# A change to a kernel

A Trainium2 kernel in raw Bass. Each change is traced through the code before it is run; then its result is given, and at the end why.

## The inputs

The reference program's inputs, by name, type and shape:

~~~text
L0_attn_hidden_states: float32 [8, 512, 128]
L0_attn_Wq: float32 [128, 256]
L0_attn_Wk: float32 [128, 256]
L0_attn_Wv: float32 [128, 128]
L0_attn_Wo: float32 [128, 128]
L0_ffn_Wg: float32 [128, 512]
L0_ffn_bg: float32 [512]
L0_ffn_Wu: float32 [128, 512]
L0_ffn_bu: float32 [512]
L0_ffn_Wd: float32 [512, 128]
L0_ffn_bd: float32 [128]
L0_ffn_Wq: float32 [128, 512]
L0_ffn_keys: float32 [4, 64, 2, 64]
L0_ffn_down_embed: float32 [512, 128]
L0_ffn_up_embed: float32 [512, 128]
L1_attn_norm1_w: float32 [128]
L1_attn_norm2_w: float32 [128]
L1_attn_in_proj_w: float32 [128, 512]
L1_attn_in_proj_b: float32 [512]
L1_attn_conv_w: float32 [256, 1, 3]
L1_attn_conv_b: float32 [256]
L1_attn_dt_w: float32 [256, 64]
L1_attn_dt_b: float32 [64]
L1_attn_bp_w: float32 [256, 64]
L1_attn_bp_b: float32 [64]
L1_attn_cp_w: float32 [256, 64]
L1_attn_cp_b: float32 [64]
L1_attn_s2i_w: float32 [64, 256]
L1_attn_s2i_b: float32 [256]
L1_attn_D_param: float32 [256]
L1_attn_out_w: float32 [256, 128]
L1_attn_out_b: float32 [128]
L1_attn_gate_w: float32 [128, 4]
L1_attn_gate_b: float32 [4]
L1_attn_e_w1: float32 [4, 128, 512]
L1_attn_e_b1: float32 [4, 512]
L1_attn_e_w2: float32 [4, 512, 128]
L1_attn_e_b2: float32 [4, 128]
L1_ffn_Wqkv: float32 [6, 128, 3072]
L1_ffn_q_scale: float32 [6, 64]
L1_ffn_k_scale: float32 [6, 64]
L1_ffn_Wo: float32 [6, 1024, 128]
L1_ffn_ln_g: float32 [6, 128]
L1_ffn_ln_b: float32 [6, 128]
L1_ffn_W1: float32 [6, 128, 682]
L1_ffn_b1: float32 [6, 682]
L1_ffn_W2: float32 [6, 341, 128]
L1_ffn_b2: float32 [6, 128]
~~~

## The kernel

This version passes the check below. Parts that the changes do not touch are left out, as marked.

~~~python
from contextlib import ExitStack
import numpy as np
import concourse.bass as bass
from concourse import mybir
from concourse.alu_op_type import AluOpType as ALU
ACT = mybir.ActivationFunctionType
F32 = mybir.dt.float32
F32R = mybir.dt.float32r
BF16 = mybir.dt.bfloat16
AX = mybir.AxisListType
P = 128
SEQS, SEQ = 8, 512
TILE = 128
TILES = SEQ // TILE
DEPTH = 6
HEADS, DH = 16, 64
HALF = DH // 2
WIN = 32
KEYS = 2 * WIN
# ... lines 20 to 23 left out
NORM_MIN = 1e-12
LN_SHIFT = 20
PAIRS = HEADS // 2
SIDES = 2
HS = HEADS // SIDES
PS = HS // 2
NS = SIDES * TILES
JOBS = 8
# ... lines 32 to 48 left out
        self.first = isinstance(layer, int) and layer == 0 and seq == 0
# ... lines 50 to 57 left out
    def up(self):
        self.n += 1
        return self.sem, 1
    def nth(self, n, turn=0):
        if isinstance(turn, Turn):
            value = turn.value(self.per, n + self.primed)
        else:
            value = turn * self.per + (n + self.primed) if self.per else n
        assert not isinstance(value, int) or value > 0
        return self.sem, value
    def last(self, turn=0):
# ... lines 69 to 71 left out
def network(nc, xf, wh_dram, wt_dram, tab_dram, const, depth, seqs):
    with ExitStack() as ctx:
        def sb(name, shape, dt=F32):
            return ctx.enter_context(nc.sbuf_tensor("c_" + name, shape, dt))
        def sig(name, per=0, primed=0):
            return Signal(ctx.enter_context(nc.semaphore("c_" + name)), per, primed)
        ident, ones_mean, ones_head, col = const.ident, const.mean, const.head, const.col
        WH = sb("WH", [P, H_V], F32R)
        WL = sb("WL", [P, H_V], F32R)
        WV = sb("WV", [P, SIDES, VS])
# ... lines 82 to 87 left out
        sq = sb("sq", [P, 2, SEQ])
        lnr = sb("lnr", [P, SEQ])
        tAB = sb("tAB", [P, 2, 2, 2, SEQ])
        F = sb("F", [P, 2, 2, SEQ])
        QK = sb("QK", [P, SIDES, 2, PS, SEQ])
        VO = sb("VO", [P, SIDES, WINDOWS // 2, VR])
        VE = sb("VE", [P, SIDES, WINDOWS // 2 - 1, VR])
        OT = sb("OT", [P, PAIRS, 2, WINDOWS // 2, WIN])
# ... lines 96 to 101 stand in the diff
        csq = sb("csq", [P, SEQ])
        rstd = sb("rstd", [P, SEQ])
        xn = sb("xn", [P, SEQ])
        hh = sb("hh", [P, 3, SEQ])
        stage = sb("stage", [P, 2, SEQ])
        S = ctx.enter_context(nc.psum_tensor("c_S", [P, 2, 2, 512], F32))
        PA = ctx.enter_context(nc.psum_tensor("c_PA", [P, 512], F32))
        PB = ctx.enter_context(nc.psum_tensor("c_PB", [P, 512], F32))
        PC = ctx.enter_context(nc.psum_tensor("c_PC", [P, 512], F32))
        PD = ctx.enter_context(nc.psum_tensor("c_PD", [P, 512], F32))
# ... lines 112 to 114 left out
        wv_in = [sig(f"wv_in{i}") for i in range(SIDES)]
# ... lines 116 to 121 left out
        scales = sig("scales", 1)
        split = sig("split", 2 * PIECES)
        shifted = sig("shifted", 2)
        projected = sig("projected", 2 * JOBS)
        squared = sig("squared", 2 * JOBS)
        prods = sig("prods", 2 * JOBS)
        added = sig("added", JOBS)
        summed = sig("summed", JOBS)
# ... lines 130 to 136 stand in the diff
        ve_in = [sig(f"ve_in{i}", 64) for i in range(4)]
        s_done = sig("s_done", NS)
        maxed = sig("maxed", NS)
        exps = sig("exps", NS)
        rs_ready = sig("rs_ready", NS)
        p_ready = sig("p_ready", NS)
        pt_done = sig("pt_done", NS)
        pt_copied = sig("pt_copied", NS)
        pv_done = sig("pv_done", NS)
        po_copied = sig("po_copied", NS)
# ... lines 147 to 161 left out
        def back(n, d, now, prev):
            return (n - d, now) if n >= d else (n - d + NS, prev)
        def job(n, now, nxt):
            return (n - 2) % NS, nxt if n >= 2 else now
        def job_before(n, now, nxt):
            return (n - 3) % NS, nxt if n >= 3 else now
        def v_unit(n, now, nxt):
            return (n + 3) % NS, nxt if n >= 5 else now
# ... lines 170 to 175 left out
        def turns(eng, step):
            def one(now, nxt, prev, new=None, fresh=False):
                for n in range(NS):
                    step(n, now, nxt, prev, new, fresh)
            def at(l, s):
                return Turn(l, s, seqs)
            for n in range(2, NS):
# ... lines 183 to 191 left out
                one(at(l, s), at(l, s + 1) if s + 1 < seqs else None, at(l, s - 1))
            for n in range(NS):
                step(n, None, None, at(l, seqs - 1), None, False)
        with nc.Block() as block:
            @block.sync
            def _(sp):
                def heads_of(layer):
# ... lines 199 to 205 stand in the diff
                                i, to = HALF * (2 * c + r), 64 * r + HALF * half
                                sp.dma_start(QK[to:to + HALF, side, kind, 2 * sub + c, :], F[i:i + HALF, kind, half, :]).then_inc(perm[j].sem, 16)
                def shift_values(side, part, turn):
                    v = 4 * side + 2 * part
                    sp.wait_ge(*v_put.nth(v + 2, turn))
                    lo, hi = (0, 3) if part == 0 else (3, 7)
                    for r in range(2):
                        a, b = slice(64 * r, 64 * r + WIN), slice(64 * r + WIN, 64 * r + KEYS)
                        sp.dma_start(VE[a, side, lo:hi, :], VO[b, side, lo:hi, :]).then_inc(ve_in[2 * side + part].sem, 16)
                        sp.dma_start(VE[b, side, lo:hi, :], VO[a, side, lo + 1:hi + 1, :]).then_inc(ve_in[2 * side + part].sem, 16)
                def load_piece(k, layer):
                    if k >= 2:
                        sp.wait_ge(*split.nth(2 * (k - 2) + 2, Turn(layer, 0, 1)))
                    sp.dma_start(stage[:, k % 2, :], heads_of(layer)[:, H_QK + 512 * k:H_QK + 512 * k + 512]).then_inc(wh_in[k % 2].sem, 16)
                def load_values(side, layer):
                    sp.dma_start(WV[:, side, :], heads_of(layer)[:, H_V + VS * side:H_V + VS * side + VS]).then_inc(wv_in[side].sem, 16)
                def load_scales(layer):
                    sp.dma_start(WN[:, :], heads_of(layer)[:, H_P:]).then_inc(wp_in.sem, 16)
                def load_tail(layer, lo, hi, done, *free):
                    w = wt_dram[bass.ds(layer, 1)].rearrange("a p c -> (a p) c") if not isinstance(layer, int) else wt_dram[layer]
                    for f in free:
# ... lines 227 to 238 stand in the diff
                            load_piece(0, new)
                            load_piece(1, new)
                        if n == 2:
                            sp.wait_ge(*v_done.nth(4, now))
                            load_values(0, new)
                            load_piece(2, new)
                        if n == 4:
                            load_piece(3, new)
                        if n == 5:
                            sp.wait_ge(*v_done.nth(8, now))
# ... lines 249 to 257 left out
                sp.dma_start(base[:, :, :, :], tab_dram).then_inc(base_in.sem, 16)
                for side in range(SIDES):
                    load_values(side, 0)
# ... lines 261 to 264 left out
                turns(sp, step)
            @block.gpsimd
            def _(pool):
                nc.gpsimd.memset(x1s[:, 0:1], 0.0).then_inc(*zeroed.up())
                def normalise(n, turn):
                    pool.wait_ge(*rs_ready.nth(n + 1, turn))
                    p = Pb[:, n % 2]
                    nc.gpsimd.tensor_tensor(p, p, rs[:, n % 2, :].unsqueeze(2).broadcast_to([P, HS, KEYS]), ALU.mult).then_inc(*p_ready.up())
                def add_squares(j, turn):
                    pool.wait_ge(*squared.nth(2 * j + 2, turn))
                    nc.gpsimd.tensor_tensor(sq[:, 0], sq[:, 0], sq[:, 1], ALU.add).then_inc(*added.up())
                def rotate(j, turn):
# ... lines 277 to 279 left out
                    elif not turn.first:
                        pool.wait_ge(*perm[j - 2 + JOBS].nth(0, turn))
                    nc.gpsimd.tensor_tensor(F[:, j % 2], tAB[:, j % 2, 0], tAB[:, j % 2, 1], ALU.add).then_inc(*rotated.up())
                def step(n, now, nxt, prev, new, fresh):
                    j, tj = job(n, now, nxt)
                    jb, tb = job_before(n, now, nxt)
                    if tb:
                        add_squares(jb, tb)
                    if now:
                        normalise(n, now)
                    if tj:
                        rotate(j, tj)
                turns(pool, step)
            @block.scalar
            def _(act):
                def square(j, half, turn):
                    act.wait_ge(*prods.nth(2 * j + half + 1, turn))
                    if j or not turn.first:
                        act.wait_ge(*(added if half else summed).nth(j, turn))
# ... lines 299 to 316 stand in the diff
                    act.wait_ge(*pv_done.nth(n + 1, turn))
                    if i == 0 and not turn.first:
                        act.wait_ge(*wo_done.nth(PS * side + PS - PAIRS, turn))
                    nc.scalar.activation(OT[:, PS * side:PS * side + PS, :, 2 * i:2 * i + 2, :].rearrange("p c e j q -> p e c (j q)"),
                                         S[:, n % 2, :, 0:PS * KEYS].rearrange("p e (c k) -> p e c k", c=PS), ACT.Copy).then_inc(*po_copied.up())
                def norm_squares(turn):
                    act.wait_ge(*cen_done.nth(1, turn))
                    nc.scalar.activation(csq[:, :], PC[:, :], ACT.Square).then_inc(*csq_ready.up())
                def norm_root(turn):
                    act.wait_ge(*var_done.nth(1, turn))
                    nc.scalar.activation(csq[:, :], S[:, 1, 1, :], ACT.Ln, bias=col["eps5"]).then_inc(*lnv.up())
                    act.wait_ge(*lnv.nth(1, turn))
                    nc.scalar.activation(rstd[:, :], csq[:, :], ACT.Exp, scale=-0.5).then_inc(*rstd_ready.up())
# ... lines 330 to 333 left out
                def gates(turn):
                    act.wait_ge(*g_copied.nth(3, turn))
                    for c, (_, m) in enumerate(FCH):
                        nc.scalar.activation(hh[0:m, c], hh[0:m, c], ACT.Gelu, bias=par("b1", 3 + c)[0:m, :]).then_inc(*gelus.up())
                    nc.scalar.preload_act_table_set("natural_log_exp_and_others")
                def step(n, now, nxt, prev, new, fresh):
                    jb, tb = job_before(n, now, nxt)
                    m, tm = back(n, 1, now, prev)
                    if tb:
                        square(jb, 0, tb)
                        square(jb, 1, tb)
# ... lines 345 to 350 left out
                    if tb:
                        inverse_norm(jb, tb)
# ... lines 353 to 365 left out
            def _(pe):
# ... lines 367 to 372 left out
                def first(j, turn):
# ... lines 374 to 377 left out
                    if j or not turn.first:
                        pe.wait_ge(*squared.nth(2 * j - 1, turn))
                    proj(j, 0, turn, PA)
                def second(j, turn, v, tv):
                    if tv:
                        pe.wait_ge(*v_put.nth(v + 1, tv))
                    elif j:
                        pe.wait_ge(*squared.nth(2 * j, turn))
# ... lines 386 to 394 stand in the diff
                        pe.wait_ge(*squared.nth(2 * j, tj))
                    elif v == 5:
                        pe.wait_ge(*squared.nth(2 * JOBS, turn))
                    if turn.seq == 0 and i == 0:
                        pe.wait_ge(wv_in[side].sem, turn.layer * 16 + 16)
                    at = turn.seq * (SEQ + 1) + i * TILE
                    for a in range(2):
                        for r in range(2):
                            mm = nc.tensor.matmul(PB[64 * r:64 * r + 64, a * VR:(a + 1) * VR], xf[:, at + KEYS * a:at + KEYS * a + KEYS],
                                                  WV[:, side, r * VR:(r + 1) * VR], start=True, stop=True)
                    mm.then_inc(*v_done.up())
                def scores(n, turn):
                    side, i = divmod(n, TILES)
                    if n >= 2 or not turn.first:
                        pe.wait_ge(*po_copied.nth(n - 1, turn))
                    if i == 0:
                        for j in range(4 * side, 4 * side + 4):
                            pe.wait_ge(*perm[j].nth(128, turn))
                    for r in range(2):
                        nc.tensor.matmul(S[:, n % 2, r, 0:PS * KEYS], const.identb, const.mask[i > 0], start=True, stop=False, skip_group_check=True)
                    for c in range(PS):
                        for b in range(4):
                            q0, k0 = i * TILE + WIN * b, keys(4 * i + b)
                            for r in range(2):
                                rows = slice(64 * r, 64 * r + 64)
                                mm = nc.tensor.matmul(S[WIN * b:WIN * b + WIN, n % 2, r, c * KEYS:(c + 1) * KEYS], QK[rows, side, 0, c, q0:q0 + WIN],
                                                      QK[rows, side, 1, c, k0:k0 + KEYS], start=False, stop=c == PS - 1, skip_group_check=True)
                    mm.then_inc(*s_done.up())
                def turn_probs(n, turn):
                    pe.wait_ge(*p_ready.nth(n + 1, turn))
                    for c in range(PS):
                        mm = nc.tensor.transpose(S[:, n % 2, 0, c * TILE:(c + 1) * TILE],
                                                 Pb[:, n % 2, 2 * c:2 * c + 2, :].rearrange("p r k -> p (r k)"), ident)
                    mm.then_inc(*pt_done.up())
                def values(n, turn):
                    side, i = divmod(n, TILES)
                    if i % 2 == 0:
                        pe.wait_ge(*ve_in[2 * side + i // 2].nth(64, turn))
                    pe.wait_ge(*pt_copied.nth(n + 1, turn))
                    pe.nop(nofuse=True)
                    for c in range(PS):
# ... lines 436 to 442 left out
                def out_proj(p, turn):
# ... lines 444 to 446 left out
                    pe.wait_ge(*po_copied.nth(TILES * (p // PS + 1), turn))
# ... lines 448 to 452 left out
                def centre(turn):
                    pe.wait_ge(*x1_ready.nth(2, turn))
                    nc.tensor.matmul(PC[:, :], const.cen, x1s[:, 0:SEQ], start=True, stop=True).then_inc(*cen_done.up())
# ... lines 456 to 481 left out
                def step(n, now, nxt, prev, new, fresh):
                    j, tj = job(n, now, nxt)
                    jb, tb = job_before(n, now, nxt)
# ... lines 485 to 508 left out
                    if tj:
                        second(j, tj, v, tv)
# ... lines 511 to 530 left out
            def _(dve):
                def shift(turn, now):
                    if now and not now.first:
# ... lines 534 to 538 left out
                def products(j, half, turn):
                    kind = j % 2
                    bank, table = (PB, base[:, kind, 0:2]) if half else (PA, base[:, kind, 1:3])
                    if j == 0 and not half and turn.seq == 0:
                        dve.wait_ge(*scales.nth(1, Turn(turn.layer, 0, 1)))
                    dve.wait_ge(*projected.nth(2 * j + half + 1, turn))
                    if j >= 2:
                        dve.wait_ge(*rotated.nth(j - 1, turn))
                    elif not turn.first:
                        dve.wait_ge(*rotated.nth(j - 1, turn))
                    nc.vector.scalar_tensor_tensor(out=tAB[:, kind, half], in0=bank[:, :].unsqueeze(1).broadcast_to([P, 2, SEQ]),
# ... lines 550 to 559 stand in the diff
                    if i == 0 and not turn.first:
                        dve.wait_ge(*pv_done.nth(TILES * side + TILES - NS, turn))
# ... lines 562 to 570 stand in the diff
                        dve.wait_ge(*p_ready.nth(n - 1, turn))
                    nc.vector.reciprocal(rs[:, n % 2], sums[:, n % 2]).then_inc(*rs_ready.up())
                def pt_copy(n, turn):
                    dve.wait_ge(*pt_done.nth(n + 1, turn))
                    if n or not turn.first:
                        dve.wait_ge(*pv_done.nth(n, turn))
                    nc.vector.tensor_copy(PTs[:, :, :].rearrange("p c q -> p (c q)"), S[:, n % 2, 0, :]).then_inc(*pt_copied.up())
                HALVES = ((slice(0, 64), 0), (slice(64, P), 1))
# ... lines 579 to 587 left out
                def scale(turn):
                    dve.wait_ge(*rstd_ready.nth(1, turn))
                    nc.vector.scalar_tensor_tensor(out=xn[:, :], in0=PC[:, :], scalar=par("g"), in1=rstd[:, :],
                                                   op0=ALU.mult, op1=ALU.mult).then_inc(*xnorm.up())
                    dve.wait_ge(*xnorm.nth(1, turn))
                    nc.vector.tensor_scalar(xn[:, :], xn[:, :], par("b"), None, ALU.add).then_inc(*xn_ready.up())
                def hidden(c, turn):
# ... lines 595 to 597 left out
                    nc.vector.scalar_tensor_tensor(out=hh[0:m, c], in0=PC[0:m, :], scalar=par("b1", c)[0:m, :],
                                                   in1=hh[0:m, c], op0=ALU.add, op1=ALU.mult).then_inc(*h_ready.up())
# ... lines 600 to 615 left out
                def step(n, now, nxt, prev, new, fresh):
                    j, tj = job(n, now, nxt)
                    jb, tb = job_before(n, now, nxt)
                    v, tv = v_unit(n, now, nxt)
# ... lines 620 to 625 left out
                    if prev and n == 4:
                        scale(prev)
# ... lines 628 to 630 left out
                        v_copy(v, tv)
                    if tj:
                        products(j, 0, tj)
                    if now:
                        inv_sum(n, now)
                    if prev and n == 6:
                        hidden(0, prev)
                    if prev and n == 7:
# ... lines 639 to 648 stand in the diff
                        shift(nxt, now)
                    if new is not None:
                        for at, k in ((1, 0), (2, 1), (4, 2), (6, 3)):
                            if n == at:
                                divide(k, new)
                for i in range(2):
                    nc.vector.memset(nb[:, i, :], 0.0).then_inc(*layer_done.prime())
                dve.wait_ge(*zeroed.nth(1))
                shift(Turn(0, 0, seqs), None)
# ... lines 658 to 682 left out
BIG = 1e30
# ... lines 684 to 687 left out
def level0(nc, x, w_dram, const, seqs):
    with ExitStack() as ctx:
        def sb(name, shape, dt=F32):
            return ctx.enter_context(nc.sbuf_tensor("a_" + name, shape, dt))
        def sig(name, per=0, primed=0):
            return Signal(ctx.enter_context(nc.semaphore("a_" + name)), per, primed)
        ident, ones_mean, ones_head, col = const.ident, const.mean, const.head, const.col
# ... lines 695 to 732 left out
        PD = 31 * TILES
# ... lines 734 to 740 left out
        centred = sig("centred", 1)
# ... lines 742 to 746 left out
        job = sig("job", 25)
# ... lines 748 to 779 left out
        with nc.Block() as block:
            @block.sync
            def _(sp):
                sp.dma_start(W[:, :], w_dram).then_inc(w_in.sem, 16)
            @block.gpsimd
            def _(pool):
# ... lines 786 to 790 left out
                with pool.Fori(0, seqs) as turn:
                    masked.n = 0
                    for h in range(HEADS):
# ... lines 794 to 796 left out
                        nc.gpsimd.tensor_tensor(a, a, both, ALU.mult).then_inc(*masked.up())
                        nc.gpsimd.tensor_tensor(b, b, both, ALU.mult).then_inc(*masked.up())
                    masked.full()
            @block.scalar
            def _(act):
# ... lines 802 to 806 left out
                def routing(t, turn):
                    act.wait_ge(*dlt_ready.nth(t + 1, turn))
                    nc.scalar.activation(ex8[:, :, :], dlt[:, :, :], ACT.Exp).then_inc(*ex8_ready.up())
# ... lines 810 to 813 left out
                def squares(turn):
                    act.wait_ge(*centred.nth(1, turn))
                    nc.scalar.activation(csq[:, :], cen[:, :], ACT.Square).then_inc(*squared.up())
                def root(turn):
                    act.wait_ge(*var_done.nth(1, turn))
                    nc.scalar.activation(csq[:, :], B[:, 1, :], ACT.Ln, bias=col["eps5"]).then_inc(*lnv.up())
                    act.wait_ge(*lnv.nth(1, turn))
                    nc.scalar.activation(rstd[:, :], csq[:, :], ACT.Exp, scale=-0.5).then_inc(*rstd_ready.up())
                def body(turn, following):
# ... lines 823 to 825 left out
                    for n, i in enumerate(for_act):
                        what, b = jobs[i]
                        act.wait_ge(*job.nth(i + 1, turn))
# ... lines 829 to 839 left out
                    def group_out(g):
                        act.wait_ge(*av_done.nth(4 * g + 4, turn))
                        nc.scalar.activation(U[:, g, :], B[:, 6 + g % 2, :], ACT.Identity, bias=W[:, A_EPS + g:A_EPS + g + 1]).then_inc(*u_ready.up())
                    for h in range(HEADS):
# ... lines 844 to 847 left out
                        nc.scalar.activation(AT[:, h % 2, :], B[:, s:s + 3, :].rearrange("p a b -> p (a b)")[:, 0:SPANS],
                                             ACT.Square, scale=0.25).then_inc(*weighed.up())
# ... lines 850 to 855 left out
                    for c in range(4):
                        act.wait_ge(*gate_done.nth(c + 1, turn))
                        nc.scalar.activation(gs[:, c, :], B[:, c, :], ACT.Silu, bias=W[:, A_BG + c:A_BG + c + 1]).then_inc(*gs_ready.up())
# ... lines 859 to 871 left out
                    nc.scalar.activation(sgate[:, :], B[:, 6, :], ACT.Silu, bias=W[:, A_BD:A_BD + 1]).then_inc(*gate_ready.up())
# ... lines 873 to 880 left out
            def _(pe):
# ... lines 882 to 894 left out
                def body(turn, following):
# ... lines 896 to 899 left out
                    for i, (what, b) in enumerate(jobs):
# ... lines 901 to 917 left out
                        mm.then_inc(*job.up())
# ... lines 919 to 954 left out
                    def up(c):
                        if c >= 2:
                            pe.wait_ge(*h_ready.nth(c - 1, turn))
                        nc.tensor.matmul(B[:, 4 + c % 2, :], W[:, A_U + c * P:A_U + (c + 1) * P], xn[:, :], start=True, stop=True).then_inc(*up_done.up())
# ... lines 959 to 1002 left out
            def _(dve):
                def centre(turn):
                    dve.wait_ge(*mean_done.nth(1, turn))
                    nc.vector.tensor_tensor(cen[:, :], x[:, bass.ds(turn * SEQ, SEQ)], B[:, 0, :], ALU.subtract).then_inc(*centred.up())
                def normal(turn):
                    dve.wait_ge(*rstd_ready.nth(1, turn))
                    nc.vector.tensor_tensor(xn[:, :], cen[:, :], rstd[:, :], ALU.mult).then_inc(*xn_ready.up())
                def route(t, turn):
# ... lines 1011 to 1014 left out
                    nc.vector.tensor_tensor(cand[:, :, :, :], mx_.unsqueeze(3).broadcast_to([P, 4, TOP, TOP]),
                                                    my_.unsqueeze(2).broadcast_to([P, 4, TOP, TOP]), ALU.add).then_inc(*peer.up())
# ... lines 1017 to 1021 left out
                    nc.vector.scalar_tensor_tensor(out=xm[:, :, :], in0=penx[:, :, :], scalar=-BIG, in1=sim[:, t, 0:4, 0:TOP],
                                                           op0=ALU.mult, op1=ALU.add).then_inc(*peer.up())
                    nc.vector.scalar_tensor_tensor(out=ym[:, :, :], in0=peny[:, :, :], scalar=-BIG, in1=sim[:, t, 4:8, :],
                                                           op0=ALU.mult, op1=ALU.add).then_inc(*peer.up())
# ... lines 1026 to 1030 left out
                    nc.vector.tensor_scalar(nmax[:, :], c8[:, :, 0], -1.0, None, ALU.mult).then_inc(*peer.up())
                    dve.wait_ge(*peer.last(turn))
                    nc.vector.tensor_tensor(dlt[:, :, :], c8[:, :, :], nmax[:, :].unsqueeze(2).broadcast_to([P, 4, TOP]), ALU.add).then_inc(*dlt_ready.up())
                    nc.vector.tensor_tensor(D[:, :, :, :], xm[:, :, :].unsqueeze(3).broadcast_to([P, 4, TOP, 64]),
                                                       ym[:, :, :].unsqueeze(2).broadcast_to([P, 4, TOP, 64]), ALU.add).then_inc(*d_ready.up())
                def choose(t, turn):
# ... lines 1037 to 1046 left out
                    nc.vector.tensor_scalar(pacc[:, :], E[:, 0, :], rZ[:, 0:1], None, ALU.mult).then_inc(*peer.up())
                    for h in range(1, 4):
                        dve.wait_ge(*peer.last(turn))
                        nc.vector.scalar_tensor_tensor(out=pacc[:, :], in0=E[:, h, :], scalar=rZ[:, h:h + 1], in1=pacc[:, :],
                                                               op0=ALU.mult, op1=ALU.add).then_inc(*peer.up())
# ... lines 1052 to 1054 left out
                    nc.vector.tensor_scalar(rest[:, :], tot[:, :], -1.0, 4.0, ALU.mult, ALU.add).then_inc(*peer.up())
# ... lines 1056 to 1058 left out
                    nc.vector.tensor_tensor(M[:, t, :], pacc[:, :], sg[:, t, :], ALU.mult).then_inc(*m_ready.up())
                nc.vector.memset(tot[:, :], 0.0).then_inc(*out_done.prime())
                def body(turn, following):
# ... lines 1062 to 1065 left out
                    for n, i in enumerate(for_dve):
                        what, b = jobs[i]
                        if what == "sim":
                            dve.wait_ge(*job.nth(i + 1, turn))
                            nc.vector.tensor_copy(sim[:, b].rearrange("p g k -> p (g k)"), bank(i)).then_inc(*dve_out.up())
                        else:
# ... lines 1072 to 1074 left out
                            nc.vector.scalar_tensor_tensor(out=dst[:, b, :], in0=high[:, a % 2].bitcast(F32), scalar=W[:, low:low + 1],
                                                           in1=bank(i), op0=ALU.mult, op1=ALU.add).then_inc(*dve_out.up())
# ... lines 1077 to 1083 left out
                    def divide(g):
                        dve.wait_ge(*den_done.nth(g + 1, turn))
                        nc.vector.tensor_tensor(U[:, g, :], U[:, g, :], B[:, 7 - g % 2, :], ALU.mult).then_inc(*o_ready.up())
                    def gate(c):
                        dve.wait_ge(*up_done.nth(c + 1, turn))
                        dve.wait_ge(*gs_ready.nth(c + 1, turn))
                        nc.vector.scalar_tensor_tensor(out=hT[:, c, :], in0=B[:, 4 + c % 2, :], scalar=W[:, A_BU + c:A_BU + c + 1],
                                                       in1=gs[:, c, :], op0=ALU.add, op1=ALU.mult).then_inc(*h_ready.up())
# ... lines 1092 to 1108 left out
                    nc.vector.tensor_tensor(rden[:, :], B[:, 7, :], sgate[:, :], ALU.mult).then_inc(*gated.up())
# ... lines 1110 to 1136 left out
def level1(nc, x, xf, s1, w_dram, const, seqs):
    with ExitStack() as ctx:
        def sb(name, shape, dt=F32):
            return ctx.enter_context(nc.sbuf_tensor("b_" + name, shape, dt))
        def sig(name, per=0, primed=0):
            return Signal(ctx.enter_context(nc.semaphore("b_" + name)), per, primed)
        ident, ones_mean, ones_head, col = const.ident, const.mean, const.head, const.col
        T = [P, SEQ]
        W = sb("W", [P, B_END])
        cen, csq, lns, rstd, xn, nr, h1 = (sb(n, T) for n in ("cen", "csq", "lns", "rstd", "xn", "nr", "h1"))
# ... lines 1147 to 1151 left out
        S = [STATES, SEQ]
# ... lines 1153 to 1173 left out
        sums = sig("sums", 6)
# ... lines 1175 to 1205 left out
        with nc.Block() as block:
            @block.sync
            def _(sp):
                sp.dma_start(W[:, :], w_dram).then_inc(w_in.sem, 16)
# ... lines 1210 to 1224 left out
            def _(act):
                nc.scalar.preload_act_table_set("natural_log_exp_and_others")
                act.wait_ge(w_in.sem, 16)
                with act.Fori(0, seqs) as turn:
# ... lines 1229 to 1231 left out
                    def inverse_root(out, ln_out, src, eps, n):
                        act.wait_ge(*sums.nth(n, turn))
                        nc.scalar.activation(ln_out, src, ACT.Ln, bias=eps).then_inc(*lnd.up())
                        act.wait_ge(*lnd.last(turn))
                        nc.scalar.activation(out, ln_out, ACT.Exp, scale=-0.5).then_inc(*inv.up())
# ... lines 1237 to 1243 left out
                    for b in range(2):
                        act.wait_ge(*conv.nth(3 * b + 3, turn))
                        nc.scalar.activation(xm[:, b, :], ca[:, b, :], ACT.Silu, bias=par("convb", b)).then_inc(*xm_ready.up())
                    act.wait_ge(*dbc.nth(1, turn))
                    nc.scalar.activation(dt_[:, :], B[0:STATES, 0, :], ACT.Sigmoid, bias=par("dtb", 0, STATES)).then_inc(*dt_ready.up())
                    for b in range(2):
                        act.wait_ge(*in_done.nth(3 + b, turn))
                        nc.scalar.activation(sgt[:, b, :], B[:, 5 + b, :], ACT.Sigmoid, bias=par("inb", 2 + b)).then_inc(*gates.up())
# ... lines 1252 to 1259 left out
                    nc.scalar.activation(ex[:, :], ls[:, :], ACT.Exp).then_inc(*ex_ready.up())
                    for k in range(NK):
# ... lines 1262 to 1264 left out
                        nc.scalar.activation(gl[:, k % 3, :], B[:, k % 3, :], ACT.Gelu, bias=par("b1", k)).then_inc(*gelus.up())
# ... lines 1266 to 1269 left out
            def _(pe):
                pe.wait_ge(w_in.sem, 16)
                with pe.Fori(0, seqs) as turn:
# ... lines 1273 to 1277 left out
                    nc.tensor.matmul(B[:, 0, :], ones_mean, x[:, bass.ds(turn * SEQ, SEQ)], start=True, stop=True).then_inc(*sums.up())
                    pe.wait_ge(*sq_ready.nth(1, turn))
                    nc.tensor.matmul(B[:, 1, :], ones_mean, csq[:, :], start=True, stop=True).then_inc(*sums.up())
                    pe.wait_ge(*sq_ready.nth(2, turn))
                    nc.tensor.matmul(B[:, 2, :], ones_mean, csq[:, :], start=True, stop=True).then_inc(*sums.up())
# ... lines 1283 to 1291 left out
                    nc.tensor.matmul(B[:, 3, :], mean_s, y[:, :], start=True, stop=True).then_inc(*sums.up())
                    pe.wait_ge(*sq_ready.nth(3, turn))
                    nc.tensor.matmul(B[:, 4, :], mean_s, ysq[:, :], start=True, stop=True).then_inc(*sums.up())
# ... lines 1295 to 1302 left out
                    nc.tensor.matmul(B[:, 0, :], ones_mean, x2sq[:, :], start=True, stop=True).then_inc(*sums.up())
# ... lines 1304 to 1335 left out
            def _(dve):
# ... lines 1337 to 1340 left out
                with dve.Fori(0, seqs) as turn:
# ... lines 1342 to 1345 left out
                    dve.wait_ge(*sums.nth(1, turn))
# ... lines 1347 to 1349 left out
                    TT(xn[:, :], cen[:, :], rstd[:, :], ALU.mult).then_inc(*xn_ready.up())
                    dve.wait_ge(*xn_ready.nth(1, turn))
                    TSC(h1[:, :], xn[:, :], par("n1"), None, ALU.mult).then_inc(*n_ready.up())
                    dve.wait_ge(*n_ready.nth(1, turn))
                    dve.wait_ge(*inv.nth(2, turn))
                    TT(h1[:, :], h1[:, :], nr[:, :], ALU.mult).then_inc(*n_ready.up())
# ... lines 1356 to 1358 left out
                    for b in range(2):
                        dve.wait_ge(*xc_ready.nth(b + 1, turn))
                        TSC(ca[:, b, :], xc[:, b, 2:], par("conv", 3 * b + 2), None, ALU.mult).then_inc(*conv.up())
                        dve.wait_ge(*conv.last(turn))
                        STT(out=cb[:, b, :], in0=xc[:, b, 1:1 + SEQ], scalar=par("conv", 3 * b + 1), in1=ca[:, b, :], op0=ALU.mult, op1=ALU.add).then_inc(*conv.up())
                        dve.wait_ge(*conv.last(turn))
                        STT(out=ca[:, b, :], in0=xc[:, b, 0:SEQ], scalar=par("conv", 3 * b), in1=cb[:, b, :], op0=ALU.mult, op1=ALU.add).then_inc(*conv.up())
                    dve.wait_ge(*dt_ready.nth(1, turn))
                    TSC(omd[:, :], dt_[:, :], -1.0, 1.0, ALU.mult, ALU.add).then_inc(*ssm.up())
                    dve.wait_ge(*dbc.nth(3, turn))
                    STT(out=db[:, :], in0=B[0:STATES, 1, :], scalar=par("bpb", 0, STATES), in1=dt_[:, :], op0=ALU.add, op1=ALU.mult).then_inc(*ssm.up())
                    dve.wait_ge(*ssm.last(turn))
                    nc.vector.tensor_tensor_scan(st[:, :], omd[:, :], db[:, :], 0.0, ALU.mult, ALU.add).then_inc(*ssm.up())
                    dve.wait_ge(*ssm.last(turn))
                    STT(out=y[:, :], in0=B[0:STATES, 2, :], scalar=par("cpb", 0, STATES), in1=st[:, :], op0=ALU.add, op1=ALU.mult).then_inc(*ssm.up())
                    dve.wait_ge(*ssm.last(turn))
                    dve.wait_ge(*sums.nth(4, turn))
# ... lines 1376 to 1378 left out
                    TT(yn[:, :], yc[:, :], yrs[:, :], ALU.mult).then_inc(*ssm.up())
                    for b in range(2):
                        dve.wait_ge(*s2i.nth(b + 1, turn))
                        dve.wait_ge(*gates.nth(b + 1, turn))
                        STT(out=u1[:, b, :], in0=xm[:, b, :], scalar=par("D", b), in1=B[:, 5 + b, :], op0=ALU.mult, op1=ALU.add).then_inc(*u_ready.up())
                        dve.wait_ge(*u_ready.last(turn))
                        STT(out=u2[:, b, :], in0=u1[:, b, :], scalar=par("s2ib", b), in1=sgt[:, b, :], op0=ALU.add, op1=ALU.mult).then_inc(*u_ready.up())
# ... lines 1386 to 1388 left out
                    TSC(h2[:, :], x2[:, :], par("n2"), None, ALU.mult).then_inc(*n_ready.up())
                    dve.wait_ge(*n_ready.nth(3, turn))
                    dve.wait_ge(*inv.nth(4, turn))
                    TT(h2[:, :], h2[:, :], nr2[:, :], ALU.mult).then_inc(*n_ready.up())
# ... lines 1393 to 1396 left out
                    for t in range(TILES):
                        other = lg[:, t * EXPERTS:(t + 1) * EXPERTS].unsqueeze(1).broadcast_to([P, EXPERTS, EXPERTS])
                        own = lg[:, t * EXPERTS:(t + 1) * EXPERTS].unsqueeze(2).broadcast_to([P, EXPERTS, EXPERTS])
# ... lines 1400 to 1405 left out
                    TT(ls[:, :].rearrange("p (t e) -> p t e", t=TILES), lt, mxl[:, :].unsqueeze(2).broadcast_to([P, TILES, EXPERTS]), ALU.subtract).then_inc(*ls_ready.up())
                    flat = lambda a: a.rearrange("p a b -> p (a b)")
                    TT(flat(eq[:, :, :]), flat(eq[:, :, :]), W[:, B_LT:B_LT + TE * EXPERTS], ALU.mult).then_inc(*route.up())
# ... lines 1409 to 1414 left out
                    STT(out=exs[:, :], in0=rank[:, :], scalar=2.0, in1=ex[:, :], op0=ALU.is_lt, op1=ALU.mult).then_inc(*route.up())
# ... lines 1416 to 1420 left out
                    TT(wt[:, :].rearrange("p (t e) -> p t e", t=TILES), exs[:, :].rearrange("p (t e) -> p t e", t=TILES),
                                rz[:, :].unsqueeze(2).broadcast_to([P, TILES, EXPERTS]), ALU.mult).then_inc(*route.up())
# ... lines 1423 to 1427 left out
                    dve.wait_ge(*wb_ready.nth(EXPERTS, turn))
                    for k in range(NK):
                        dve.wait_ge(*gelus.nth(k + 1, turn))
                        if k >= 3:
                            dve.wait_ge(*eo_used.nth(k - 2, turn))
                        TT(hw[:, k % 3, :], gl[:, k % 3, :], wb[:, k // 4, :], ALU.mult).then_inc(*hw_ready.up())
                    dve.wait_ge(*eo_used.nth(NK, turn))
                    TT(s1[:, bass.ds(turn * SEQ, SEQ)], x2[:, :], B[:, 7, :], ALU.add).then_inc(*out_done.up())
# ... lines 1436 to 1442 stand in the diff
    def __init__(self, c32, c16):
        self.ident = c32[:, C_ID:C_ID + P]
        self.mean = c32[:, C_MEAN:C_MEAN + P]
        self.head = c32[:, C_HEAD:C_HEAD + P]
        self.mean64 = c32[0:STATES, C_M64:C_M64 + P]
        self.tri = c32[:, C_TRI:C_TRI + P]
# ... lines 1449 to 1454 stand in the diff
        stored = ctx.enter_context(nc.semaphore("kept"))
        with nc.Block() as block:
            @block.sync
            def _(sp):
                for dram, sbuf in pairs:
                    sp.dma_start(dram, sbuf).then_inc(stored, 16)
                sp.wait_ge(stored, 16 * len(pairs))
def result(nc, x_kept, s1_kept, xf, out_dram, seqs):
    with ExitStack() as ctx:
        def sb(name):
            return ctx.enter_context(nc.sbuf_tensor("d_" + name, [P, seqs * SEQ], F32))
        def sig(name):
            return Signal(ctx.enter_context(nc.semaphore("d_" + name)))
# ... lines 1468 to 1471 left out
        with nc.Block() as block:
# ... lines 1473 to 1479 left out
            def _(dve):
                for i in range(seqs):
                    dve.wait_ge(*gates.nth(2 * i + 2))
                    dve.wait_ge(loads[i], 32)
                    nc.vector.tensor_tensor(g[:, part[i]], g[:, part[i]], s1[:, part[i]], ALU.mult).then_inc(*prod.up())
# ... lines 1485 to 1487 left out
            def _(sp):
                for i in range(seqs):
                    sp.dma_start(s1[:, part[i]], s1_kept[:, part[i]]).then_inc(loads[i], 16)
                    sp.dma_start(x[:, part[i]], x_kept[:, part[i]]).then_inc(loads[i], 16)
                for i in range(seqs):
                    sp.wait_ge(*total.nth(i + 1))
                    sp.dma_start(out_dram[:, part[i]], g[:, part[i]]).then_inc(stored.sem, 16)
                sp.wait_ge(stored.sem, 16 * seqs)
def program(nc, x_dram, wa, wb, wh, wt, tab, c32_dram, out_dram):
    with ExitStack() as ctx:
        def sb(name, shape, dt=F32, at=ctx):
            return at.enter_context(nc.sbuf_tensor(name, shape, dt))
        xf = sb("xf", [P, SEQS * (SEQ + 1)])
        c32 = sb("c32", [P, C_END])
# ... lines 1502 to 1505 left out
        const = Constants(c32, c16)
        with ExitStack() as early:
            x = sb("x", [P, SEQS * SEQ], at=early)
            with nc.Block() as block:
                @block.sync
                def _(sp):
                    sp.dma_start(x[:, :], x_dram).then_inc(loaded, 16)
                    sp.dma_start(c32[:, :], c32_dram).then_inc(loaded, 16)
                    sp.wait_ge(loaded, 32)
# ... lines 1515 to 1567 left out
    before = np.tril(np.ones((EXPERTS, EXPERTS)), -1).reshape(1, -1)
# ... lines 1569 to 1582 left out
def pack_network(d):
    a = {n[7:]: v for n, v in d.items() if n.startswith("L1_ffn_")}
    H = np.zeros((DEPTH, P, H_END), np.float32)
    T = np.zeros((DEPTH, P, T_END), np.float32)
    qkv, n = a["Wqkv"], HEADS * DH
    v = qkv[:, :, 2 * n:].reshape(DEPTH, P, SIDES, PS, 2, DH)
    H[:, :, H_V:H_V + n] = v.transpose(0, 1, 2, 4, 3, 5).reshape(DEPTH, P, n)
    qk = qkv[:, :, 0:2 * n].reshape(DEPTH, P, 2, JOBS // 2, 4, 2, HALF)
    H[:, :, H_QK:H_QK + 2 * n] = qk.transpose(0, 1, 3, 2, 5, 4, 6).reshape(DEPTH, P, 2 * n)
    for i, s in enumerate((a["q_scale"], a["k_scale"])):
        for half in range(2):
            H[:, :, H_P + 2 * i + half] = np.tile(s[:, half * HALF:(half + 1) * HALF], (1, 4))
# ... lines 1595 to 1606 left out
def rotary_tables():
    f = np.float32
    half = np.arange(0, DH, 2, dtype=f)
    inv_freq = f(1.0) / f(10000.0) ** (half / f(DH))
    t = np.arange(SEQ, dtype=f)
    angle = t[:, None] * inv_freq[None, :]
    base = (half + f(0.4 * DH)) / f(1.4 * DH)
    scale = base[None, :] ** ((t - f(SEQ // 2)) / f(WIN // 2))[:, None]
    c, s = np.cos(angle), np.sin(angle)
    q = f(QK_SCALE)
    pairs = ((c * scale * q, s * scale * q), (c / scale, s / scale))
    tables = np.stack([t for c, s in pairs for t in (-s, c, s)]).astype(f)
    return np.tile(tables.transpose(2, 0, 1), (4, 1, 1))
def constants():
    c = np.zeros((P, C_END), np.float32)
    c[:, C_ID:C_ID + P] = np.eye(P)
# ... lines 1623 to 1628 stand in the diff
    i = p % WIN
    inner = (k >= i) & (k <= i + WIN)
    first = np.where(p < WIN, k <= i, inner)
    for n, ok in enumerate((first, inner)):
        c[:, C_MASK + n * PS * KEYS:C_MASK + (n + 1) * PS * KEYS] = np.tile(np.where(ok, 0.0, -BIG), (1, PS))
    for i, v in enumerate(COLS.values()):
        c[:, C_COL + i] = v
    return c
def kernel(**inputs):
    import concourse.bacc as bacc
    from concourse.bass_utils import run_bass_kernel_spmd
    d = {n: np.asarray(v) for n, v in inputs.items()}
# ... lines 1641 to 1653 left out
    for name, a in arrays.items():
        a = np.ascontiguousarray(a)
        given[f"in_{name}"] = a
        args.append(nc.dram_tensor(f"in_{name}", a.shape, mybir.dt.from_np(a.dtype), kind="ExternalInput").ap())
    out = nc.dram_tensor("out", (P, SEQS * SEQ), F32, kind="ExternalOutput").ap()
# ... lines 1659 to 1661 left out
    return np.ascontiguousarray(y.reshape(P, SEQS, SEQ).transpose(1, 2, 0)).reshape(x.shape)
~~~

## The check

Each version is built for the chip and then run in the instruction-level simulator with its race detector on. The run must end, and the outputs must be finite and agree with the reference within bounds. A version can fail by a data race, a semaphore race, a deadlock, NaN or inf, wrong values, a read of memory that it has not written, or a refusal by the build. The simulator fills memory that was never written with NaN and refuses most reads of bytes that still belong to an earlier tile.

## Change 1, to the kernel above

~~~diff
--- before.py
+++ after.py
@@ -96,6 +96,9 @@
         nb = sb("nb", [P, 2, HS])
         sums = sb("sums", [P, 2, HS])
         rs = sb("rs", [P, 2, HS])
+        nr = sb("nr", [P, 2, HS])
+        lq = sb("lq", [P, TILES * 4])
+        rq = sb("rq", [P, SIDES, TILES, HS])
         Pb = sb("Pb", [P, 2, HS, KEYS])
         PTs = sb("PTs", [P, PS, TILE])
         x1s = sb("x1s", [P, 1 + SEQ])
@@ -130,7 +133,9 @@
         logs = sig("logs", JOBS)
         rinvs = sig("rinvs", JOBS)
         rotated = sig("rotated", JOBS)
-        finished = sig("finished", JOBS)
+        finished = sig("finished", JOBS // 2)
+        rq_ready = sig("rq_ready", JOBS // 2)
+        centred = sig("centred", NS)
         perm = [sig(f"perm{j}", 128) for j in range(JOBS)]
         v_done = sig("v_done", NS)
         v_put = sig("v_put", NS)
@@ -199,7 +204,10 @@
                     return wh_dram[bass.ds(layer, 1)].rearrange("a p c -> (a p) c") if not isinstance(layer, int) else wh_dram[layer]
                 def permute(j, turn):
                     side, sub, kind = j // 4, j % 4 // 2, j % 2
-                    sp.wait_ge(*finished.nth(j + 1, turn))
+                    if kind:
+                        sp.wait_ge(*finished.nth(j // 2 + 1, turn))
+                    else:
+                        sp.wait_ge(*rotated.nth(j + 1, turn))
                     for c in range(2):
                         for r in range(2):
                             for half in range(2):
@@ -227,12 +235,15 @@
                         sp.wait_ge(*f)
                     sp.dma_start(WT[:, lo:hi], w[:, lo:hi]).then_inc(done.sem, 16)
                 def step(n, now, nxt, prev, new, fresh):
+                    j, tj = job(n, now, nxt)
                     jb, tb = job_before(n, now, nxt)
                     v, tv = v_unit(n, now, nxt)
                     if v % 2 and tv:
                         shift_values(v // 4, v % 4 // 2, tv)
-                    if tb:
+                    if tb and jb % 2:
                         permute(jb, tb)
+                    if tj and j % 2 == 0:
+                        permute(j, tj)
                     if new is not None:
                         if n == 0:
                             load_scales(new)
@@ -299,18 +310,26 @@
                     nc.scalar.activation(sq[:, half], (PB if half else PA)[:, :], ACT.Square).then_inc(*squared.up())
                 def inverse_norm(j, turn):
                     act.wait_ge(*summed.nth(j + 1, turn))
+                    if j % 2 == 0:
+                        if j or not turn.first:
+                            act.wait_ge(*rq_ready.nth(j // 2, turn))
+                        nc.scalar.activation(lq[:, :], PD[:, 0:TILES * 4], ACT.Ln, bias=col["tiny"], scale=float(2 ** LN_SHIFT)).then_inc(*logs.up())
+                        act.wait_ge(*logs.nth(j + 1, turn))
+                        nc.scalar.activation(lq[:, :], lq[:, :], ACT.Exp, bias=col["shift"], scale=-0.5).then_inc(*rinvs.up())
+                        return
                     nc.scalar.activation(lnr[:, :], PD[:, :], ACT.Ln, bias=col["tiny"], scale=float(2 ** LN_SHIFT)).then_inc(*logs.up())
                     act.wait_ge(*logs.nth(j + 1, turn))
                     nc.scalar.activation(PD[:, :], lnr[:, :], ACT.Exp, bias=col["shift"], scale=-0.5).then_inc(*rinvs.up())
                 def exp(n, turn):
-                    act.wait_ge(*maxed.nth(n + 1, turn))
+                    side, t = divmod(n, TILES)
+                    act.wait_ge(*centred.nth(n + 1, turn))
                     if n >= 2 or not turn.first:
                         act.wait_ge(*pt_done.nth(n - 1, turn))
                         act.wait_ge(*rs_ready.nth(n - 1, turn))
                     for i in range(HS):
                         c, r = i // 2, i % 2
                         e = nc.scalar.activation(Pb[:, n % 2, i, :], S[:, n % 2, r, c * KEYS:(c + 1) * KEYS], ACT.Exp,
-                                                 bias=nb[:, n % 2, r * PS + c:r * PS + c + 1], scale=1.0, accum_out=sums[:, n % 2, i:i + 1])
+                                                 bias=nr[:, n % 2, i:i + 1], scale=rq[:, side, t, i:i + 1], accum_out=sums[:, n % 2, i:i + 1])
                     e.then_inc(*exps.up())
                 def out_copy(n, turn):
                     side, i = divmod(n, TILES)
@@ -386,9 +405,15 @@
                     proj(j, 1, turn, PB)
                 def sumsq(j, turn):
                     pe.wait_ge(*added.nth(j + 1, turn))
-                    if j or not turn.first:
-                        pe.wait_ge(*finished.nth(j, turn))
-                    nc.tensor.matmul(PD[:, :], ones_head, sq[:, 0], start=True, stop=True).then_inc(*summed.up())
+                    if j % 2 == 0:
+                        if j or not turn.first:
+                            pe.wait_ge(*finished.nth(j // 2, turn))
+                        for t in range(TILES):
+                            mm = nc.tensor.matmul(PD[:, 4 * t:4 * t + 4], sq[:, 0, t * TILE:(t + 1) * TILE], const.heads, start=True, stop=True)
+                        mm.then_inc(*summed.up())
+                    else:
+                        pe.wait_ge(*rq_ready.nth(j // 2 + 1, turn))
+                        nc.tensor.matmul(PD[:, :], ones_head, sq[:, 0], start=True, stop=True).then_inc(*summed.up())
                 def v_proj(v, turn, j, tj):
                     side, i = divmod(v, TILES)
                     if tj:
@@ -550,10 +575,15 @@
                                                    scalar=WP[:, 2 * kind + half:2 * kind + half + 1], in1=table, op0=ALU.mult, op1=ALU.mult)\
                         .then_inc(*prods.up())
                 def finish(j, turn):
+                    dve.wait_ge(*rinvs.nth(j + 1, turn))
+                    if j % 2 == 0:
+                        sub = j % 4 // 2
+                        nc.vector.tensor_scalar(rq[:, j // 4, :, 4 * sub:4 * sub + 4], lq[:, :].rearrange("p (t h) -> p t h", t=TILES), 1.0 / NORM_MIN, None, ALU.min)\
+                            .then_inc(*rq_ready.up())
+                        return
                     dve.wait_ge(*rotated.nth(j + 1, turn))
-                    dve.wait_ge(*rinvs.nth(j + 1, turn))
-                    nc.vector.scalar_tensor_tensor(out=F[:, j % 2], in0=PD[:, :].unsqueeze(1).broadcast_to([P, 2, SEQ]), scalar=1.0 / NORM_MIN,
-                                                   in1=F[:, j % 2], op0=ALU.min, op1=ALU.mult).then_inc(*finished.up())
+                    nc.vector.scalar_tensor_tensor(out=F[:, 1], in0=PD[:, :].unsqueeze(1).broadcast_to([P, 2, SEQ]), scalar=1.0 / NORM_MIN,
+                                                   in1=F[:, 1], op0=ALU.min, op1=ALU.mult).then_inc(*finished.up())
                 def v_copy(v, turn):
                     side, i = divmod(v, TILES)
                     dve.wait_ge(*v_done.nth(v + 1, turn))
@@ -562,9 +592,14 @@
                     nc.vector.tensor_copy(VO[:, side, 2 * i:2 * i + 2, :].rearrange("p j c -> p (j c)"), PB[:, :]).then_inc(*v_put.up())
                 def row_max(n, turn):
                     dve.wait_ge(*s_done.nth(n + 1, turn))
-                    nc.vector.tensor_reduce(nb[:, n % 2].rearrange("p (r c) -> p r c", r=2),
+                    side, t = divmod(n, TILES)
+                    nc.vector.tensor_reduce(nb[:, n % 2].rearrange("p (c r) -> p r c", r=2),
                                             S[:, n % 2, :, 0:PS * KEYS].rearrange("p r (c k) -> p r c k", c=PS),
                                             AX.X, ALU.max, negate=True).then_inc(*maxed.up())
+                    dve.wait_ge(*maxed.nth(n + 1, turn))
+                    if t == 0:
+                        dve.wait_ge(*rq_ready.nth(2 * side + 2, turn))
+                    nc.vector.tensor_tensor(nr[:, n % 2], nb[:, n % 2], rq[:, side, t], ALU.mult).then_inc(*centred.up())
                 def inv_sum(n, turn):
                     dve.wait_ge(*exps.nth(n + 1, turn))
                     if n >= 2 or not turn.first:
@@ -639,10 +674,10 @@
                         hidden(2, prev)
                     if tj:
                         products(j, 1, tj)
+                    if tb:
+                        finish(jb, tb)
                     if now:
                         pt_copy(n, now)
-                    if tb:
-                        finish(jb, tb)
                     if prev and n == 7:
                         finish_turn(prev)
                     if nxt and now and n == 0:
@@ -1436,7 +1471,8 @@
                     for q in mine:
                         q.full()
 C_ID, C_MEAN, C_HEAD, C_M64, C_TRI, C_CEN, C_MASK = (i * P for i in range(7))
-C_COL = C_MASK + 2 * PS * KEYS
+C_HOT = C_MASK + 2 * PS * KEYS
+C_COL = C_HOT + 4
 COLS = {"tiny": 2.0 ** -64, "shift": LN_SHIFT / 2 * float(np.log(2.0)), "eps5": 1e-5, "eps6": 1e-6}
 C_END = C_COL + len(COLS)
 class Constants:
@@ -1449,6 +1485,7 @@
         self.col = {n: c32[:, C_COL + i:C_COL + i + 1] for i, n in enumerate(COLS)}
         self.identb = c16[:, 0:P]
         self.cen = c32[:, C_CEN:C_CEN + P]
+        self.heads = c32[:, C_HOT:C_HOT + 4]
         self.mask = [c16[:, P + i * PS * KEYS:P + (i + 1) * PS * KEYS] for i in range(2)]
 def keep(nc, pairs):
     with ExitStack() as ctx:
@@ -1623,6 +1660,7 @@
     c[:, C_MEAN:C_MEAN + P] = 1.0 / P
     c[:, C_HEAD:C_HEAD + P] = np.kron(np.eye(4), np.ones((HALF, HALF)))
     c[:, C_CEN:C_CEN + P] = np.eye(P) - 1.0 / P
+    c[:, C_HOT:C_HOT + 4] = np.arange(P)[:, None] // HALF == np.arange(4)[None, :]
     c[:, C_M64:C_M64 + P] = 1.0 / STATES
     c[:, C_TRI:C_TRI + P] = np.triu(np.ones((P, P)))
     p, k = np.arange(P)[:, None], np.arange(KEYS)[None, :]
~~~

### Trace

1. The diff, hunk by hunk.
 - Buffers: `nr` [P,2,HS], `lq` [P,16], `rq` [P,2,4,8].
 - Signals: `finished` drops to 4 per turn; `rq_ready` (4) and `centred` (8) are new.
 - SP: `permute` of an even job waits `rotated`, and `step` moves it from step j+3 to step j+2. It reads F[:,0] and writes QK kind 0.
 - ACT: `inverse_norm` takes an even path through `lq`; `exp` uses `nr` as bias and `rq` as scale.
 - PE: even `sumsq` is four N=4 matmuls into PD with `const.heads`.
 - DVE: even `finish` writes `rq`; odd `finish` uses F[:,1]; `row_max` adds `nr`; `finish` goes ahead of `pt_copy`.
 - Constants: four columns `C_HOT`, with `C_COL` moved up by four.

2. Constants. `C_COL = C_HOT + 4`, and C_END follows, so c32 grows by four columns. `heads` is [128,4], one-hot by p//32, and `constants` fills it. The tile matmul has lhsT sq[:,0,128 tokens] and rhs heads, so PD[token, 4t+h] is the sum over head h's 32 rows. `ones_head` gives the same sum, replicated. All operands are fp32 and the output is 16 columns of one bank. The values agree.

3. Is the head order right? `permute` sends F rows HALF*(2c+r) to QK pair 2*sub+c at 64r, so the head within a side is 4*sub+2c+r. `rq` is written at 4*sub+h with h=2c+r, and `exp` reads i with c=i//2, r=i%2. `nb` is now viewed "(c r)", so its index is 2c+r too. S partition 32b+q is the token within tile i, the same row as `rq`. The bias is -max·rq and the scale is rq, which equals softmax of the normalised scores; -1e30 times a positive rq still gives 0. The order holds.

4. PD and `lq`, jobs 0 to 2.
 - Job 0: summed=1, Ln into lq (logs 1), Exp (rinvs 1), `finish` gives rq_ready=1.
 - Job 1: PE waits `rq_ready.nth(1)`, so Ln has read PD; summed=2; `finish` gives finished=1.
 - Job 2: PE waits `finished.nth(1)`, and ACT waits `rq_ready.nth(1)` before rewriting lq.
 - Job 6 waits finished 3 and rq_ready 3, and ends at rq_ready=4. Job 7 ends at finished=4. On a later turn, nth(0) is the previous turn's full count.
 These accesses are ordered.

5. Can `rq` be overwritten under `exp`? `finish(0, nxt)` runs at step 3 and writes side 0. It follows `inv_sum(3)`, which waits `exps.nth(4)`, so exp 0 to 3 have read side 0. `finish(4, nxt)` at step 7 follows `inv_sum(7)`. `row_max` at t=0 waits rq_ready 2 or 4, and `centred` carries that to ACT. For `nr[n%2]`, s_done(n) requires po_copied of n-2, which descends from exps of n-2. The tensor_reduce to tensor_tensor dependency has its own `maxed` wait, and the Trainium skill's VectorE page names a semaphore among what removes the stale read in a same-engine read-after-write. All close.

6. Is F[:,0] safe? `permute` of an even job waits `rotated.nth(j+1)`, so the pool's add has landed. A later turn's `rotate` waits perm[j-2+8]; the corresponding wait for j>=2 is among omitted lines 277 to 279. Nothing here depends on `finished`.

7. Can `finish` ahead of `pt_copy` close a cycle? `finish(jb)` needs rinvs, which needs `summed`, which needs PE's `sumsq(jb)`. A cycle would need PE or ACT to do work that depends on pt_copied(n) ahead of it. The PE step order is in omitted lines 485 to 508 and 511 to 530; no cycle follows from the printed lines.

8. Is QK safe now that even jobs permute a step earlier? `permute(0, nxt)` writes QK[:, 0, 0, 0:2, :] over all 512 tokens. `scores(n, now)` for n=0..3 reads QK[rows, 0, 0, c, q0:q0+32]; n=3 reads tokens 384 to 511. No line makes `permute` wait for `s_done`.
 - Before: job 0 was permuted after `finished(0)`, issued by DVE in step 3 behind `inv_sum(3)` and `pt_copy(3)`. That implied exps(3), and so scores(3). Job 4 likewise finished in step 7, behind unit 7. The protection was exact and incidental.
 - Now: in step 2 job 0's `permute` itself waits `rotated.nth(1, nxt)` only.

9. What does rotated(0, nxt) imply? On Pool it follows `normalise(2)`, so rs_ready 3, exps 3 and scores(2). Its operands need prods 1 and 2, so projected 1 and 2, from PE's `first`/`second` in step 2. SP's preceding wait in that step is finished(7, now), which DVE issues after `inv_sum(2)`. Every printed chain reaches unit 2, none unit 3.

10. Could PE program order close it? Matmuls finish in order, so issuing scores(3) before step 2's `second` would cover it. The step order is omitted. `scores(n)` waits `po_copied.nth(n-1)`, the copy of unit n-2. If ACT's `back(n, 1)` drives `out_copy`, that copy falls in step n-1, which fits scores(n) at step n. The printed helpers offer no unit n+1. Then scores(3) is issued after the step 2 projections, and eight DMAs may write QK while it reads. Job 4 at step 6 against scores(7) is the same case on side 1, as is every later turn.

11. Weighing: arithmetic, PD, `lq`, `rq` and `nr` are ordered. The exposed access is the early even permute into QK against the last `scores` of the same side, whose only former guard was the moved `finished` wait. The forecast is an unordered SBUF access; the doubt is the omitted PE order, which could cover it.

Verdict before the run: it fails with a data race (chance of passing: 33 in 100).

### Result

The version failed with a data race.

~~~text
RaceCondition: Single-core race (core 0)
WRITE(c_QK) without proper synchronization with prior op READ(c_QK) which is PE instruction #2423, but this WRITE is only synchronized with PE instructions through #2416. The current op is SDMA packets on HWDGE queue of SP (qSPDynamicHW) engines 0,1,2,3,4,5,6,7,8,9,10,11,12,13,14,15 (#92 on engine 0).
Prior Instruction I-9928 :  PE Matmult out=[dt.float32@c_S_set+1024:[[2048, 32], [1, 64]]] in=[dt.float32@c_QK_set+2400:[[8192, 64], [1, 64]], dt.float32@c_QK_set+384:[[8192, 64], [1, 32]]] start_tensor_calc=False stop_tensor_calc=False tile_size=(64, 32) tile_position=(0, 0) 
Current Instruction I-2879 :  SP DMACopy wait:S[c_rotated]>=9 out=[dt.float32@c_QK_set:[[8192, 32], [1, 512]]] in=[dt.float32@c_F_set:[[2048, 32], [1, 512]]] queue=qSPDynamicHW mode=Copy oob_is_err=True cce_op=AluOpType.bypass single_packet=False ant_dge_precooked=False  update:S[c_perm0]+=16
~~~

## Trying a fix

Step 8 found it. The SP write waiting `c_rotated` >= 9 is job 0 of the second turn; the PE read at c_QK offset 384 is unit 3's `scores`, #2423, covered only through #2416. A repair needs the side's last `s_done` before each even permute; job 4 against unit 7 included.

~~~diff
--- before.py
+++ after.py
@@ -208,4 +208,6 @@
                         sp.wait_ge(*finished.nth(j // 2 + 1, turn))
                     else:
+                        if not turn.first:
+                            sp.wait_ge(*s_done.nth(TILES * side + TILES - NS, turn))
                         sp.wait_ge(*rotated.nth(j + 1, turn))
                     for c in range(2):
~~~

The wait counts unit 3 or unit 7 of the previous turn, whose increment sits on the last matmul of `scores`; matmuls finish in order, so all reads of that side are over. Odd jobs keep their guard through `inv_sum`. The risk is a deadlock: SP now holds back its later loads until that unit, and left-out lines 249 to 257 could load something PE needs first. The printed lines show no such cycle. Chance of passing: 82 in 100.

The patched version passed the check.

The pass confirms that ordering the even permutes after the side's last `scores` removes the race; it was not run on a chip. It cures the fault. "before each even permute" is too wide: jobs 2 and 6 were already covered, since their rotation follows `normalise(4)` or the next turn's `normalise(0)`. Given up is the overlap of job 0's or 4's permute with that last unit's `scores`; the permute may still run beside the rest of the unit. The left-out loads closed no cycle.

## Why change 1 failed

The rule comes from the code and the message: a DMA's write must be ordered after an engine's earlier reads of the same bytes. Before the change, `permute` got this from `finished`, through DVE's program order behind `inv_sum`.

A chip would be exposed too: the Trainium skill's architecture overview calls unsynchronised concurrent access to one memory a real hazard. Wrong queries on a chip were not run.

The trace in hindsight. Steps 8 and 9 decided it, and both hold.

Step 10 leaned on left-out PE order ("The step order is omitted"). The message settles that doubt for job 0. Step 7 also rested on left-out PE order, and step 6 on left-out `rotate` waits; the pass of the patched version, which keeps `finish` ahead of `pt_copy`, shows no cycle there. The job 4 case on side 1 was not reported, since the run stopped first; by the printed code it is the same fault if the left-out PE order also puts unit 7's `scores` after step 6's projections, and the patched version orders it with the same wait.

To carry over. When a write into a reused buffer is moved earlier or given a new wait, work out which readers of the old contents the old wait implied, directly or through program order, and check that the waits now ahead of the write still reach all of them.
